# Conditioned mixing, split-precision attention and a quantised gated feed-forward block

A Trainium2 kernel in raw Bass, and a series of changes to it. Each change is traced through the code, then its result is given.

The kernel writes each engine's program by hand for SP, ACT, DVE, Pool and PE, with counted semaphores as the only order between engines. PE writes matmuls and transposes into the eight banks of `ps`, while ACT and DVE read those banks out, splitting float32 operands into high and low parts for `three_passes`. In the attention part, one counter `misc_ps` numbers every side job in `misc_order`, most of them in bank `MISC`, and `misc_used` counts the reads of all its items but the query, value and rank ones. The feed-forward part walks 11 units: ACT computes `silu`, and DVE or Pool multiplies it by the up projection into `hid` or `hidr`. The hidden values are then rounded in `pieces`, multiplied by `downT`, added to `x1T`, transposed back by `rows_back`, copied to `yst` and stored by SP.

## The inputs

The reference program's inputs, by name, type and shape:

~~~text
x: float32 [2, 1024, 256]
cond_1024: float32 [2, 256]
L0_cond_weight: float32 [1, 256, 256, 1]
L0_ffn_weight: float32 [256, 256]
L0_ffn_aux_weight1: float32 [256, 256]
L0_ffn_aux_weight2: float32 [256, 256]
L0_ffn_bias: float32 [256]
L1_cond_Wq1: float32 [256, 256]
L1_cond_bq1: float32 [256]
L1_cond_Wq2: float32 [256, 256]
L1_cond_bq2: float32 [256]
L1_cond_Wk1: float32 [256, 256]
L1_cond_bk1: float32 [256]
L1_cond_Wk2: float32 [256, 256]
L1_cond_bk2: float32 [256]
L1_cond_Wv: float32 [512, 256]
L1_cond_bv: float32 [256]
L1_cond_alpha: float32 []
L1_ffn_clip_x: float32 [1]
L1_ffn_clip_down: float32 [1]
L1_ffn_w_gate: float32 [704, 256]
L1_ffn_w_up: float32 [704, 256]
L1_ffn_w_down: float32 [256, 704]
~~~

## The kernel

This version passes the check below. Parts that the changes do not touch are left out, as marked.

~~~python
import math
from contextlib import ExitStack
import concourse.bass as bass
from concourse import mybir
P = 128
B, L, D, I = 2, 1024, 256, 704
DC = D // P
NQ = L // D
TOK = B * L
NT = TOK // P
TPB = L // P
HALF = 512
NH = TOK // HALF
NG = NH
IF = I // P
IREST = I - IF * P
IC = IF + 1
QMAX = 127.0
MAGIC = 1.5 * 2.0 ** 23
MIX_SCALE = 1.0 / math.sqrt(D)
ATT_SCALE = 1.0 / math.sqrt(D)
F32 = mybir.dt.float32
F32R = mybir.dt.float32r
BF16 = mybir.dt.bfloat16
ALU = mybir.AluOpType
ACT = mybir.ActivationFunctionType
X_AXIS = mybir.AxisListType.X
R_MAX = bass.bass_isa.ReduceOp.max
assert 2 * IREST == P and DC == 2 and B == 2
def misc_schedule():
# ... lines 31 to 34 left out
    extra[1].insert(0, ("rank", 0))
    for j, v in ((3, 12), (4, 13), (7, 14), (8, 15)):
        extra[j] = [("value", v)]
    extra[11], extra[12], extra[13] = [("gate", 0)], [("gate", 1)], [("up", 0)]
    order = []
    for j in range(NT):
        if j >= 3:
            order.append(("out", j - 3))
        order += extra.get(j, [])
    order += [("out", NT - 3), ("out", NT - 2), ("out", NT - 1), ("down", 0), ("down", 1), ("up", 1)]
    return extra, order
def build_block(nc, x, cond, mix_w, l0_w, l0_a1, l0_a2, l0_bias, wq1, bq1, wq2, bq2, wk1, bk1, wk2, bk2,
                wv, bv, alpha, clip_x, clip_down, w_gate, w_up, w_down, out):
    extra, misc_order = misc_schedule()
    misc_at = {item: n for n, item in enumerate(misc_order)}
    def misc_reads(item):
        return sum(i[0] not in ("query", "value", "rank") for i in misc_order[:misc_at[item] + 1])
    units = [(i, tp * L) for tp in range(B) for i in range(IF)] + [(IF, 0)]
    NU = len(units)
    POOL_UNITS = [1, 3, 5, 7, 9]
    ROWS_FIRST = 4
    WARM0 = 30
    AHEAD = 1
    def units_upto(u, on_pool):
        return sum((v in POOL_UNITS) == on_pool for v in range(u + 1))
    def sums(u):
        return 3 if u == 0 else 2 * (u + 1)
    pieces = [(0, 0, 1, "dve", "act"), (0, 1, 1, "pool", "act"), (0, 2, 1, "pool", "pool"),
              (0, 3, 1, "act", "act"), (0, 4, 1, "pool", "pool"), (0, IF, 1, "act", "pool"),
              (1, 0, 1, "dve", "act"), (1, 1, 1, "act", "act"), (1, 2, 1, "act", "act"),
              (1, 3, 2, "pool", "act"), (1, IF, 1, "act", "act"),
              (2, 0, 2, "pool", "pool"), (2, 2, 1, "dve", "act"), (2, 3, 1, "dve", "pool"),
              (2, 4, 1, "pool", "act"),
              (3, 0, 1, "pool", "act"), (3, 1, 2, "act", "pool"), (3, 3, 2, "pool", "act")]
    piece_turns = [("scale", 0), ("convert", 0), ("scale", 1), ("scale", 2), ("convert", 1), ("scale", 3),
                   ("convert", 2), ("convert", 3)]
    def upto(piece, stage, engine):
        return sum(q[stage] == engine for q in pieces[:pieces.index(piece) + 1])
    with ExitStack() as ctx:
        def sb(name, shape, dt, scope=ctx):
            return scope.enter_context(nc.sbuf_tensor(name, shape, dt))
        def sem(name):
            return ctx.enter_context(nc.semaphore(name))
        ident = sb("ident", [P, P], F32)
        identb = sb("identb", [P, P], BF16)
        ones = sb("ones", [P, P], F32)
# ... lines 81 to 86 left out
        VW = D + 2
# ... lines 88 to 93 left out
        downT = sb("downT", [P, IC, D], BF16)
        on_s = sb("on_s", [P, 2, D], F32)
        ybc = on_s
        tcol = sb("tcol", [P, NT], F32)
        amax = sb("amax", [P, NT], F32)
# ... lines 99 to 114 left out
        with ExitStack() as scope:
# ... lines 116 to 123 left out
            wk1s = sb("wk1s", [P, DC, D], F32, scope)
        a1T, wfT = x1T[:, NH - 1, :, 0:D], x1T[:, NH - 1, :, D:2 * D]
        a12 = a1
        wqT, wkT = wf, wl
# ... lines 128 to 135 left out
        with ExitStack() as scope:
            xh = sb("xh", [P, B, DC, NQ * D], F32R, scope)
            xl = sb("xl", [P, B, DC, NQ * D], F32R, scope)
            x1h = sb("x1h", [P, B, DC, L], F32R, scope)
            x1l = sb("x1l", [P, B, DC, L], F32R, scope)
# ... lines 141 to 149 left out
        with ExitStack() as scope:
            hid = sb("hid", [P, IF, TOK], F32, scope)
            hidr = sb("hidr", [P, L], F32, scope)
            hq = sb("hq", [P, IF, TOK], BF16, scope)
            hqr = sb("hqr", [P, L], BF16, scope)
            xq = sb("xq", [P, DC, TOK], BF16, scope)
            sil = sb("sil", [P, 4, L], F32, scope)
            upc = sb("upc", [P, 2, L], F32, scope)
        ps = ctx.enter_context(nc.psum_tensor("ps", [P, 8, HALF], F32))
        MISC = 7
        own_bank = {("out", NT - 1): 6, ("down", 0): 4, ("down", 1): 5, ("up", 1): 7}
        def attended(j):
            return ps[:, 6, (j % 2) * D:(j % 2 + 1) * D] if j < NT - 1 else ps[:, 3, 0:D]
        def probT_bank(j, a):
            return a + (4 if j < NT - 1 else 0)
        EARLY_V = 12
        cs = {}
        at = 0
        for name, n in (("ss", 4), ("s2", 4), ("rt", 4), ("r0", 4), ("t0", 4), ("dn", 4), ("ucol", 2), ("wbcol", 2),
# ... lines 169 to 176 left out
        def col(name, i=0, n=1):
            a = cs[name][0] + i
            return small[:, a:a + n]
        def flat(t):
            return t.rearrange("p a b -> p (a b)")
        ld_rows, ld_scal, ld_y, ld_mix = sem("ld_rows"), sem("ld_scal"), sem("ld_y"), sem("ld_mix")
# ... lines 183 to 212 left out
        pool_step, dve_step = sem("pool_step"), sem("dve_step")
        am_ready, ama_ready = sem("am_ready"), sem("ama_ready")
        scales_ready, xclip_ready = sem("scales_ready"), sem("xclip_ready")
        x0scaled_ready = sem("x0scaled_ready")
        ix_ready, xscaled_ready = sem("ix_ready"), sem("xscaled_ready")
        xq_ready, xq1_ready = sem("xq_ready"), sem("xq1_ready")
        gate_ps, up_ps, sil_ready, upc_ready = sem("gate_ps"), sem("up_ps"), sem("sil_ready"), sem("upc_ready")
        hid_dve, hid_pool = sem("hid_dve"), sem("hid_pool")
        hm_ready, hma_ready, ih_ready = sem("hm_ready"), sem("hma_ready"), sem("ih_ready")
        last_y_ready = sem("last_y_ready")
        scaled = {e: sem(f"scaled_{e}") for e in ("act", "pool")}
        clipped = {e: sem(f"clipped_{e}") for e in ("act", "pool")}
        hq_ready = {e: sem(f"hq_ready_{e}") for e in ("act", "pool")}
        yT_ps, yT_ready, y_ps, y_ready, stored = (sem("yT_ps"), sem("yT_ready"), sem("y_ps"), sem("y_ready"),
                                                  sem("stored"))
        def blocks(bank):
            return ps[:, bank, :].rearrange("p (c n) -> p c n", c=DC)
        def square(w):
            return w.rearrange("(c p) n -> p c n", p=P)
        def x_rows(b, c):
            return x[b].rearrange("(c p q) f -> c p (q f)", p=P, q=NQ)[c]
        def half(n):
            return slice((n % 2) * HALF, (n % 2 + 1) * HALF)
        def hidden(u):
            i, t = units[u]
            return hid[:, i, t:t + L] if i < IF else hidr[:]
        def piece_of(full, short, piece):
            n, i, count = piece[:3]
            s = slice(n * HALF, (n + 1) * HALF)
            return full[:, i:i + count, s] if i < IF else short[:, s]
        def multiplied(u):
            pool_has_it = u in POOL_UNITS
            return hid_pool if pool_has_it else hid_dve, units_upto(u, pool_has_it) + (not pool_has_it)
        block = ctx.enter_context(nc.Block())
        @block.sync
        def _(sp):
            sp.dma_start(wl[:], mix_w.rearrange("a (c p) n z -> p (a c) (n z)", p=P)).then_inc(ld_mix, 16)
            sp.dma_start(xn[:, 0, 0, :], x_rows(0, 0)).then_inc(ld_x[0][0], 16)
            sp.dma_start(a1[:], square(l0_a1)).then_inc(ld_a1, 16)
            sp.dma_start(wf[:], square(l0_w)).then_inc(ld_wf, 16)
            sp.dma_start(a2[:], square(l0_a2)).then_inc(ld_a2, 16)
            sp.dma_start(wq2s[:], square(wq2)).then_inc(ld_qk, 16)
            sp.dma_start(wk2s[:], square(wk2)).then_inc(ld_qk, 16)
            for c in range(DC):
                sp.dma_start(xn[:, 1, c, :], x_rows(1, c)).then_inc(ld_x[1][c], 16)
            sp.dma_start(wq1s[:], square(wq1)).then_inc(ld_q1, 16)
            sp.dma_start(wk1s[:], square(wk1)).then_inc(ld_q1, 16)
            sp.dma_start(wvf[:], wv.rearrange("(c p) n -> p c n", p=P)).then_inc(ld_v, 16)
            sp.wait_ge(g_ps, 1)
            sp.wait_ge(vec_ps, 1)
            for w, wn in ((w_gate, wgn), (w_up, wun)):
                sp.dma_start(wn[:, 0:IF, :], w[0:IF * P, :].rearrange("(c p) n -> p c n", p=P)).then_inc(ld_ffn, 16)
                for side in range(2):
                    sp.dma_start(wn[side * IREST:(side + 1) * IREST, IF, :], w[IF * P:I, :]).then_inc(ld_ffn, 16)
            sp.dma_start(wdn[:], w_down.rearrange("(c p) n -> p c n", p=P)).then_inc(ld_ffn, 16)
            for n in range(NH):
                b, q0 = n // 2, 2 * (n % 2)
                for oc in range(DC):
                    if n * DC + oc + 1 < NH * DC:
                        sp.wait_ge(y_ready, n * DC + oc + 1)
                    else:
                        sp.wait_ge(last_y_ready, 1)
                    sp.dma_start(out[b].rearrange("(c p q) f -> c p (q f)", p=P, q=NQ)[oc][:, q0 * D:(q0 + 2) * D],
                                 yst[:, n, oc, :]).then_inc(stored, 16)
            sp.wait_ge(stored, 16 * NH * DC)
        @block.scalar
        def _(act):
            act.dma_start(ybc[:], cond.partition_broadcast(P)).then_inc(ld_y, 16)
            act.dma_start(xn[:, 0, 1, :], x_rows(0, 1)).then_inc(ld_x[0][1], 16)
            act.wait_ge(ones_ready, 1)
            act.activation(col("junk"), ones[:, 0:1], ACT.Sqrt)
            def copy(dst, src, ready):
                act.activation(dst, src, ACT.Copy).then_inc(ready, 1)
            def row_norms():
                for k in range(0, B * DC, 2):
                    act.wait_ge(v_ready, k + 1)
                    act.activation(outT[:, 0, k * D:(k + 1) * D], wmix[:, k // DC, k % DC, :], ACT.Square,
                                   accum_out=col("ss", k)).then_inc(ss_ready, 1)
                act.wait_ge(s2_ready, 1)
                act.activation(col("rt", 0, 4), col("s2", 0, 4), ACT.Sqrt).then_inc(rt_ready, 1)
            def x_hi(b, c):
                act.wait_ge(ld_x[b][c], 16)
                copy(xh[:, b, c, :], xn[:, b, c, :], xh_ready)
            def mixT_hi(b):
                act.wait_ge(wT_ps, b + 1)
                copy(wTh[:, b], ps[:, 4 + b, :], wTh_ready)
            def mixed_hi(n):
                for c in range(DC):
                    act.wait_ge(ct_ps, n * DC + c + 1)
                    copy(cth[:, n % 2, c, :], ps[:, c, :], cth_ready)
            def layer0_out(n):
                for c in range(DC):
                    act.wait_ge(h_ps, n * DC + c + 1)
                    act.activation(x1T[:, n, c, :], ps[:, 2 + c, :], ACT.Tanh,
                                   bias=cols[:, C_BIAS + c:C_BIAS + c + 1]).then_inc(tanh_ready, 1)
                for c in range(DC):
                    act.wait_ge(x1T_ready, n * DC + c + 1)
                    copy(x1h[:, n // 2, c, half(n)], x1T[:, n, c, :], x1h_ready)
            row_norms()
            x_hi(0, 0)
# ... lines 313 to 342 left out
            def query_hi(g, c, src):
                act.activation(xh[:, g // 2, c, half(g)], src, ACT.Identity, bias=col("ucol", c)).then_inc(qh_ready, 1)
# ... lines 345 to 349 left out
            def value_hi(v, bank):
                copy(vh[:, v, :], ps[:, bank, 0:D], vh_ready)
            def softmax(j):
                act.wait_ge(nb_ready, j + 1)
                if j >= 2:
                    act.wait_ge(t_ps, 2 * (j - 1))
                if j >= 4:
                    act.wait_ge(o_ready, j - 3)
                act.activation(prob[:, j % 2, :], ps[:, 2 * (j % 2):2 * (j % 2) + 2, :], ACT.Exp,
                               bias=col("nb", j % 2), scale=ATT_SCALE,
                               accum_out=col("ls", j % 4)).then_inc(p_ready, 1)
            def probT_hi(j):
                for a in range(2):
                    act.wait_ge(t_ps, 2 * j + a + 1)
                    if j >= 2:
                        act.wait_ge(o_ps, j - 1)
                    copy(pth[:, j % 2, a * 4:(a + 1) * 4, :], ps[:, probT_bank(j, a), :], pth_ready)
            def out_hi(j):
                act.wait_ge(misc_ps, misc_at[("out", j)] + 1)
                act.wait_ge(rcol_ready, DC)
                for c in range(DC):
                    ins = act.activation(outT[:, c, j * P:(j + 1) * P], ps[:, own_bank.get(("out", j), MISC), c * P:(c + 1) * P], ACT.Identity,
                                         bias=col("rcol", c * B + j // TPB))
                ins.then_inc(misc_used, 1)
# ... lines 374 to 395 left out
            for j in range(1, NT):
# ... lines 397 to 400 left out
                if j >= 2:
                    softmax(j)
                for item in extra.get(j, []):
                    if item[0] != "rank":
                        extra_read(item)
            probT_hi(NT - 2)
            probT_hi(NT - 1)
            out_hi(NT - 3)
            act.activation(col("junk"), ones[:, 0:1], ACT.Silu)
            for item in misc_order[misc_at[("out", NT - 2)]:]:
                if item[0] == "out":
                    out_hi(item[1])
                else:
                    extra_read(item)
            def round_off(dst, src, clipped, count, ready):
                act.wait_ge(clipped, count)
                act.activation(dst, src, ACT.Identity, bias=-MAGIC).then_inc(ready, 1)
            def x_round(n):
                for c in range(DC):
                    s = slice(n * HALF, (n + 1) * HALF)
                    round_off(xq[:, c, s], outT[:, c, s], xclip_ready, n * DC + c + 1, xq_ready)
            act.wait_ge(ix_ready, 1)
            t = outT[:, 1, 0:HALF]
            act.activation(t, t, ACT.Identity, scale=col("ix"), bias=MAGIC).then_inc(x0scaled_ready, 1)
            x_round(0)
            x_round(1)
            act.wait_ge(scales_ready, 1)
            def silu(u, s=slice(0, L)):
                act.activation(sil[:, u % 4, s], flat(ps[:, 4 * (u % 2):4 * (u % 2) + 2, :])[:, s], ACT.Silu,
                               scale=gus[:, units[u][0]:units[u][0] + 1]).then_inc(sil_ready, 1)
            def up_copy(u):
                m, up_row = units_upto(u, True) - 1, IC + units[u][0]
                act.wait_ge(up_ps, sums(u))
                if m >= 2:
                    act.wait_ge(hid_pool, m - 1)
                act.activation(upc[:, m % 2, :], flat(ps[:, 4 * (u % 2) + 2:4 * (u % 2) + 4, :]), ACT.Copy,
                               scale=gus[:, up_row:up_row + 1]).then_inc(upc_ready, 1)
            for u in range(NU):
                if u == 0:
                    for a in range(2):
                        act.wait_ge(gate_ps, (1, sums(0))[a])
                        silu(0, slice(a * HALF, (a + 1) * HALF))
                    continue
                act.wait_ge(gate_ps, sums(u))
                if u >= 4:
                    act.wait_ge(*multiplied(u - 4))
                silu(u)
                if u - AHEAD in POOL_UNITS:
                    up_copy(u - AHEAD)
            def rows_out(n, ocs=range(DC)):
                for oc in ocs:
                    act.wait_ge(y_ps, n * DC + oc + 1)
                    copy(yst[:, n, oc, :], ps[:, 4 + 2 * (n % 2) + oc, :], y_ready)
            act.wait_ge(ih_ready, 1)
            for what, n in piece_turns:
                for q in [q for q in pieces if q[0] == n]:
                    t = piece_of(hid, hidr, q)
                    if what == "scale" and q[3] == "act":
                        act.activation(t, t, ACT.Identity, scale=col("ih"), bias=MAGIC).then_inc(scaled["act"], 1)
                    if what == "convert" and q[4] == "act":
                        round_off(piece_of(hq, hqr, q), t, clipped["act"], upto(q, 4, "act"), hq_ready["act"])
            for n in range(NH - 1):
                rows_out(n)
            rows_out(NH - 1, [0])
        @block.vector
        def _(dve):
            steps = [0]
            def link(ins):
                steps[0] += 1
                ins.then_inc(dve_step, 1)
                dve.wait_ge(dve_step, steps[0])
            def low(dst, src, hi, ready):
                dve.tensor_tensor(dst, src, hi.bitcast(F32), ALU.subtract).then_inc(ready, 1)
            dve.memset(ones[:], 1.0).then_inc(ones_ready, 1)
            dve.wait_ge(ld_y, 16)
# ... lines 476 to 505 left out
            def mixed_lo(n):
                for c in range(DC):
                    dve.wait_ge(cth_ready, n * DC + c + 1)
                    low(ctl[:, n % 2, c, :], ps[:, c, :], cth[:, n % 2, c, :], ctl_ready)
            def layer0_add(n):
                for c in range(DC):
                    dve.wait_ge(xT_ps, n * DC + c + 1)
                    dve.wait_ge(tanh_ready, n * DC + c + 1)
                    t = x1T[:, n, c, :]
                    dve.scalar_tensor_tensor(out=t, in0=ps[:, 4 + c, :], scalar=1.0, in1=t, op0=ALU.mult,
                                             op1=ALU.add, accum_out=col("xs", n * DC + c)).then_inc(x1T_ready, 1)
# ... lines 517 to 522 left out
            dve.wait_ge(qkT_ps, 2)
            dve.tensor_copy(flat(wkT[:]), ps[:, 7, :]).then_inc(wkT_ready, 1)
            layer0_add(0)
            dve.wait_ge(gh_ready, 1)
# ... lines 527 to 568 left out
            def rank_one_vectors():
                xs = col("xs", 0, 8).rearrange("p (b h c) -> p b h c", b=B, h=2)
                link(dve.tensor_tensor(col("xsum", 0, 4).rearrange("p (b c) -> p b c", b=B), xs[:, :, 0, :],
                                       xs[:, :, 1, :], ALU.add))
                for b in range(B):
                    into = [col(v, 0, 4).rearrange("p (c b) -> p c b", b=B)[:, :, b] for v in ("vx", "vc")]
                    dve.tensor_scalar(into[0], col("xsum", b * DC, DC), col("nap", b), None,
                                      ALU.mult).then_inc(vxc_ready, 1)
                    dve.tensor_scalar(into[1], cols[:, C_COND + b * DC:C_COND + (b + 1) * DC], col("coef", b), None,
                                      ALU.mult).then_inc(vxc_ready, 1)
            def query_lo(g, c, src):
                dve.wait_ge(qh_ready, g * DC + c + 1)
                dve.scalar_tensor_tensor(out=xl[:, g // 2, c, half(g)], in0=src, scalar=col("ucol", c),
                                         in1=xh[:, g // 2, c, half(g)].bitcast(F32), op0=ALU.add,
                                         op1=ALU.subtract).then_inc(ql_ready, 1)
# ... lines 584 to 588 left out
            def value_lo(v, bank):
                dve.wait_ge(vh_ready, v + 1)
                dve.tensor_scalar(tcol[:, v:v + 1], ps[:, bank, D:D + 1], col("bb0"), None, ALU.add)
                low(vl[:, v, :], ps[:, bank, 0:D], vh[:, v, :], vl_ready)
            def row_max(j):
                dve.wait_ge(s_ps, j + 1)
                if j >= 2:
                    dve.wait_ge(p_ready, j - 1)
                link(dve.tensor_reduce(col("mx", j % 2), flat(ps[:, 2 * (j % 2):2 * (j % 2) + 2, :]), X_AXIS, ALU.max))
                link(dve.tensor_tensor(col("m2", j % 2), col("mx", j % 2), tcol[:, j:j + 1], ALU.add))
                dve.tensor_scalar(col("nb", j % 2), col("m2", j % 2), tcol[:, j:j + 1], -ATT_SCALE, ALU.subtract,
                                  ALU.mult).then_inc(nb_ready, 1)
            def probT_lo(j):
                for a in range(2):
                    dve.wait_ge(pth_ready, 2 * j + a + 1)
                    low(flat(ptl[:, j % 2, a * 4:(a + 1) * 4, :]), ps[:, probT_bank(j, a), :],
                        flat(pth[:, j % 2, a * 4:(a + 1) * 4, :]), ptl_ready)
            def attention_out(j):
                dve.wait_ge(p_ready, j + 1)
                link(dve.reciprocal(col("rl", j % 2), col("ls", j % 4)))
                dve.wait_ge(o_ps, j + 1)
                if j >= 2:
                    dve.wait_ge(misc_ps, misc_at[("out", j - 2)] + 1)
                dve.tensor_scalar(on_s[:, j % 2, :], attended(j), col("rl", j % 2), None,
                                  ALU.mult).then_inc(o_ready, 1)
            def out_max(j):
                dve.wait_ge(misc_used, misc_reads(("out", j)))
                dve.tensor_reduce(amax[:, j:j + 1], outT[:, :, j * P:(j + 1) * P], mybir.AxisListType.XY, ALU.max,
                                  apply_absolute_value=True).then_inc(am_ready, 1)
            def ffn_weight_scales(k, part):
                dve.wait_ge(ld_ffn, 16 * 7)
                wn, at_col, n = ((wgn, 0, IC // 2), (wun, IC, IC // 2), (wdn, 2 * IC, DC // 2))[k]
                s = slice(at_col + part * n, at_col + (part + 1) * n)
                link(dve.tensor_reduce(wmax[:, s], wn[:, part * n:(part + 1) * n, :], X_AXIS, ALU.max,
                                       apply_absolute_value=True))
                link(dve.tensor_scalar(wsc[:, s], wmax[:, s], 1.0 / QMAX, None, ALU.mult))
                dve.reciprocal(winv[:, s], wsc[:, s]).then_inc(winv_ready, 1)
# ... lines 626 to 641 left out
                def extra_lo(item):
                    dve.wait_ge(misc_ps, misc_at[item] + 1)
                    if item[0] == "query":
                        query_lo(item[1], item[2], ps[:, MISC, :])
                    else:
                        value_lo(item[1], MISC)
# ... lines 648 to 687 left out
            dve.wait_ge(scales_ready, 1)
            def multiply(u, s=slice(0, L)):
                i, k = units[u][0], u % 2
                dve.scalar_tensor_tensor(out=hidden(u)[:, s], in0=flat(ps[:, 4 * k + 2:4 * k + 4, :])[:, s],
                                         scalar=gus[:, IC + i:IC + i + 1], in1=sil[:, u % 4, s], op0=ALU.mult,
                                         op1=ALU.mult).then_inc(hid_dve, 1)
            def hidden_max(u):
                dve.tensor_reduce(hmax[:, u:u + 1], hidden(u), X_AXIS, ALU.max,
                                  apply_absolute_value=True).then_inc(hm_ready, 1)
            due = []
            for u in range(NU):
# ... lines 699 to 701 left out
                if u == 0:
                    for a in range(2):
                        dve.wait_ge(sil_ready, a + 1)
                        dve.wait_ge(up_ps, (1, sums(0))[a])
                        multiply(0, slice(a * HALF, (a + 1) * HALF))
                else:
                    dve.wait_ge(sil_ready, u + 2)
                    dve.wait_ge(up_ps, sums(u))
                    multiply(u)
                for v in [u] + [v for v in due if v <= u - 1]:
# ... lines 712 to 723 left out
            def down_out(n):
                for c in range(DC):
                    dve.wait_ge(yT_ps, n * DC + c + 1)
                    t = x1T[:, n, c, :]
                    dve.scalar_tensor_tensor(out=t, in0=ps[:, 2 * (n % 2) + c, :], scalar=col("dsc", c), in1=t,
                                             op0=ALU.mult, op1=ALU.add).then_inc(yT_ready, 1)
            for n in range(NH):
                for q in pieces:
                    if q[0] != n:
                        continue
                    t = piece_of(hid, hidr, q)
                    if q[3] == "dve":
                        link(dve.tensor_scalar(t, t, col("ih"), MAGIC, ALU.mult, ALU.add))
                    else:
                        dve.wait_ge(scaled[q[3]], upto(q, 3, q[3]))
                    dve.tensor_scalar(t, t, MAGIC + QMAX, MAGIC - QMAX - 1.0, ALU.min,
                                      ALU.max).then_inc(clipped[q[4]], 1)
                if n == 0:
                    link(dve.tensor_scalar(col("dsc", 0, 2), wsc[:, 12:14], col("hs"), None, ALU.mult))
                if n >= 1:
                    down_out(n - 1)
            down_out(NH - 1)
            dve.wait_ge(y_ps, NH * DC)
            dve.tensor_copy(yst[:, NH - 1, DC - 1, :], ps[:, 4 + 2 * ((NH - 1) % 2) + DC - 1, :]).then_inc(last_y_ready, 1)
        @block.gpsimd
        def _(pool):
            pool.memset(ident[:], 0.0).then_inc(zeroed, 1)
            pool.wait_ge(zeroed, 1)
            pool.affine_select(out=ident[:], in_=ident[:], compare_op=ALU.not_equal, fill=1.0, base=0,
                               pattern=[[-1, P]], channel_multiplier=1).then_inc(ident_ready, 1)
            pool.wait_ge(ident_ready, 1)
            pool.tensor_copy(identb[:], ident[:]).then_inc(ident_ready, 1)
            vectors = [(0, cond.rearrange("b (c p) -> (b c) p", p=P))]
            vectors += [(at_row, v.rearrange("(c p) -> c p", p=P)) for at_row, v in
                        ((C_BIAS, l0_bias), (C_BQ1, bq1), (C_BK1, bk1), (C_BQ2, bq2), (C_BK2, bk2), (C_BV, bv))]
            def x_lo(b, c, ready):
                pool.wait_ge(xh_ready, DC * b + c + 1)
                pool.tensor_tensor(xl[:, b, c, :], xn[:, b, c, :], xh[:, b, c, :].bitcast(F32),
                                   ALU.subtract).then_inc(ready, 1)
# ... lines 763 to 770 left out
            def link(ins):
                steps[0] += 1
                ins.then_inc(pool_step, 1)
                pool.wait_ge(pool_step, steps[0])
            def x1_lo(n):
                for c in range(DC):
                    pool.wait_ge(x1h_ready, n * DC + c + 1)
                    pool.tensor_tensor(x1l[:, n // 2, c, half(n)], x1T[:, n, c, :],
                                       x1h[:, n // 2, c, half(n)].bitcast(F32), ALU.subtract).then_inc(x1l_ready, 1)
            for c in range(DC):
                x_lo(1, c, xl1_ready)
            for n in range(NH):
                x1_lo(n)
            for k, wn in enumerate((wgn, wun, wdn)):
# ... lines 785 to 798 left out
            pool.wait_ge(ix_ready, 1)
            second = [(c, slice(n * HALF, (n + 1) * HALF)) for n in range(2, NH) for c in range(DC)]
            for c, s in second:
                pool.tensor_scalar(outT[:, c, s], outT[:, c, s], col("ix"), MAGIC, ALU.mult,
                                   ALU.add).then_inc(xscaled_ready, 1)
            for m, (c, s) in enumerate(second):
                pool.wait_ge(xclip_ready, 2 * DC + m + 1)
                pool.tensor_scalar(xq[:, c, s], outT[:, c, s], -MAGIC, 1.0, ALU.add, ALU.mult).then_inc(xq1_ready, 1)
            for m, u in enumerate(POOL_UNITS):
                pool.wait_ge(sil_ready, u + 2)
                pool.wait_ge(upc_ready, m + 1)
                pool.tensor_tensor(hidden(u), upc[:, m % 2, :], sil[:, u % 4, :], ALU.mult).then_inc(hid_pool, 1)
            pool.wait_ge(hid_pool, len(POOL_UNITS))
            pool.wait_ge(hm_ready, NU + 1)
            pool.partition_all_reduce(col("hma"), col("hm"), P, R_MAX).then_inc(hma_ready, 1)
            pool.wait_ge(ih_ready, 1)
            for what, n in piece_turns:
                for q in [q for q in pieces if q[0] == n]:
                    t = piece_of(hid, hidr, q)
                    if what == "scale" and q[3] == "pool":
# ... lines 819 to 824 left out
        def _(pe):
            def square_T(bank, w):
                for i in range(DC):
                    for o in range(DC):
                        last = pe.transpose(ps[:, bank, i * D + o * P:i * D + (o + 1) * P], w[:, o, i * P:(i + 1) * P],
                                            ident[:])
                return last
            def square_mm(bank, aT, b):
                for m in range(DC):
                    for k in range(DC):
                        last = pe.matmul(ps[:, bank, m * D:(m + 1) * D], aT[:, k, m * P:(m + 1) * P], b[:, k, :],
                                         start=(k == 0), stop=(k == DC - 1))
                return last
            def keep_warm(bank, n):
                for _ in range(n):
                    pe.matmul(ps[:, bank, :], identb[:], gateT[:, 0, 0:HALF], start=True, stop=True)
            def three_passes(dst, operands, before=None):
                passes = [p for ah, al, bh, bl in operands for p in ((ah, bh), (ah, bl), (al, bh))]
                for n, (a, b) in enumerate(passes):
                    if before:
                        before(n)
                    last = pe.matmul(dst, a, b, start=(n == 0), stop=(n == len(passes) - 1))
                return last
# ... lines 848 to 903 left out
            pe.wait_ge(ld_rows, 16 * 7)
            pe.transpose(ps[:, 6, 0:16], rows[:], ident[0:16, 0:16]).then_inc(rowsT_ps, 1)
            square_mm(3, wfT, a12).then_inc(m_ps, 1)
            pe.wait_ge(ld_qk, 32)
# ... lines 908 to 937 left out
            def query(g, c, bank):
                b = g // 2
                pe.wait_ge(x1l_ready, DC * (g + 1))
                return three_passes(ps[:, bank, :], [(gh[:, k, c * P:(c + 1) * P], gl[:, k, c * P:(c + 1) * P],
                                                      x1h[:, b, k, half(g)], x1l[:, b, k, half(g)])
                                                     for k in range(DC)])
            pe.wait_ge(ctl_ready, DC * NH)
            pe.wait_ge(gl_ready, 1)
            for c in range(DC):
# ... lines 947 to 949 left out
            def value(v, bank):
                b, t = v // TPB, slice((v % TPB) * P, (v % TPB + 1) * P)
                if v % 4 == 0:
                    pe.wait_ge(x1l_ready, DC * (v // 4 + 1))
                return three_passes(ps[:, bank, 0:VW], [(x1h[:, b, k, t], x1l[:, b, k, t], wvh[:, k, :], wvl[:, k, :])
                                                        for k in range(DC)])
            def scores(j):
# ... lines 957 to 960 left out
                if j < 2:
                    pe.wait_ge(tanh_ready, DC * NH)
                else:
                    pe.wait_ge(p_ready, j - 1)
# ... lines 965 to 970 left out
            def prob_T(j):
                pe.wait_ge(p_ready, j + 1)
                for a in range(2):
# ... lines 974 to 977 left out
                    for k in range(4):
                        last = pe.transpose(ps[:, probT_bank(j, a), k * P:(k + 1) * P],
                                            prob[:, j % 2, (4 * a + k) * P:(4 * a + k + 1) * P], ident[:])
                    last.then_inc(t_ps, 1)
            def attend(j):
# ... lines 983 to 988 left out
                def before(n):
                    if n == 12:
                        pe.wait_ge(ptl_ready, 2 * j + 2)
                three_passes(attended(j),
                             [(pth[:, j % 2, k, :], ptl[:, j % 2, k, :], vh[:, b * TPB + k, :], vl[:, b * TPB + k, :])
                              for k in range(TPB)], before).then_inc(o_ps, 1)
            def misc_turn(item):
                if misc_at[item] == 0:
                    pe.wait_ge(vl_ready, EARLY_V - 2)
                    return
                kind, *at_ = [i for i in misc_order[:misc_at[item]] if i not in own_bank][-1]
                if kind == "query":
                    pe.wait_ge(ql_ready, DC * at_[0] + at_[1] + 1)
                elif kind == "value":
                    pe.wait_ge(vl_ready, at_[0] + 1)
                elif kind == "rank":
                    pe.wait_ge(rcol_ready, DC)
                else:
                    pe.wait_ge(misc_used, misc_reads((kind, *at_)))
            def out_T(j):
                if ("out", j) not in own_bank:
                    misc_turn(("out", j))
                pe.wait_ge(o_ready, j + 1)
                for c in range(DC):
                    last = pe.transpose(ps[:, own_bank.get(("out", j), MISC), c * P:(c + 1) * P], on_s[:, j % 2, c * P:(c + 1) * P], ident[:])
                last.then_inc(misc_ps, 1)
            def ffn_weight_T(kind, c):
                k = {"gate": 0, "up": 1, "down": 2}[kind]
                pe.wait_ge(w8_ready, {"gate": IC, "up": 2 * IC, "down": 2 * IC + DC}[kind])
                dst = ps[:, own_bank.get((kind, c), MISC), :].bitcast(BF16)
                for i in range(IC):
                    if k < 2:
                        m = P if i < IF else IREST
                        last = pe.transpose(dst[:, i * P:i * P + m], w8[k][0:m, i * D + c * P:i * D + (c + 1) * P],
                                            identb[0:m, 0:m])
                    elif i < IF:
                        last = pe.transpose(dst[:, i * P:(i + 1) * P], w8[k][:, c * I + i * P:c * I + (i + 1) * P],
                                            identb[:])
                    else:
                        pe.transpose(dst[:, i * P:(i + 1) * P], w8[k][:, (c + 1) * I - P:(c + 1) * I], identb[:])
                        last = pe.transpose(dst[0:IREST, i * P:(i + 1) * P], w8[k][:, (c + 1) * I - IREST:(c + 1) * I],
                                            identb[:])
                return last
            def do_extra(item):
                if own_bank.get(item, MISC) == MISC:
                    misc_turn(item)
                if item[0] == "query":
                    last = query(item[1], item[2], MISC)
                elif item[0] == "value":
                    last = value(item[1], MISC)
                elif item[0] == "rank":
                    last = rank_columns()
                else:
                    last = ffn_weight_T(*item)
                last.then_inc(misc_ps, 1)
            for v in range(EARLY_V):
# ... lines 1045 to 1047 left out
                if v == 2:
                    pe.wait_ge(x1T_ready, DC * NH)
                if v in (4, 8):
                    scores(v // 4 - 1)
# ... lines 1052 to 1054 left out
            def rank_columns():
                pe.wait_ge(vxc_ready, 2 * B)
                for m in range(DC):
                    for k in range(DC):
                        for n, (w, v) in enumerate(((wvf[:, DC + k, :], "vx"), (wvf[:, k, :], "vc"))):
                            last = pe.matmul(ps[:, MISC, 2 * m:2 * m + 2], w[:, m * P:(m + 1) * P], col(v, k * B, B),
                                             start=(k == 0 and n == 0), stop=(k == DC - 1 and n == 1))
                return last
            for j in range(1, NT):
                if j >= 2:
                    scores(j)
                if j >= 3:
                    out_T(j - 3)
                items = extra.get(j, [])
                if j >= 2:
                    attend(j - 2)
# ... lines 1071 to 1084 left out
            def ffn_half(u, g, a):
                i, t0 = units[u]
                k = u % 2
                for side in range(1 if i < IF else 2):
# ... lines 1089 to 1092 left out
                    for c in range(DC):
                        last = pe.matmul(ps[lo:lo + m, 4 * k + 2 * g + a, :], (gateT, upT)[g][:, c, i * P:i * P + m],
                                         xq[:, c, t:t + HALF], start=(c == 0), stop=(c == DC - 1))
                return last.then_inc(up_ps if g else gate_ps, 1)
            def up_read(u):
                return (upc_ready, units_upto(u, True)) if u in POOL_UNITS else multiplied(u)
# ... lines 1099 to 1105 left out
            def gate(u):
                pe.wait_ge(sil_ready, u)
                for a in range(2):
                    ffn_half(u, 0, a)
            gate(2)
            for u in range(2, NU):
# ... lines 1112 to 1114 left out
                for a in range(2):
                    ffn_half(u, 1, a)
            pe.wait_ge(sil_ready, NU)
            keep_warm(4, 36)
            def down(n):
                b = n // 2
                if n == 0:
                    pe.wait_ge(*up_read(NU - 1))
                def product(i, c):
                    dst = ps[:, 2 * (n % 2) + c, :]
                    if i < IF:
                        return pe.matmul(dst, downT[:, i, c * P:(c + 1) * P], hq[:, i, n * HALF:(n + 1) * HALF],
                                         start=(i == 0), stop=False)
                    side = slice(b * IREST, (b + 1) * IREST)
                    return pe.matmul(dst, downT[side, IF, c * P:(c + 1) * P], hqr[side, half(n)], start=False,
                                     stop=True).then_inc(yT_ps, 1)
                def piece_ready(i):
                    q = [q for q in pieces if q[:2] == (n, i)]
                    if q:
                        pe.wait_ge(hq_ready[q[0][4]], upto(q[0], 4, q[0][4]))
                if n == 0:
                    for i in range(IC):
                        piece_ready(i)
                        for c in range(DC):
                            product(i, c)
                else:
                    for c in range(DC):
                        if n >= 2:
                            pe.wait_ge(yT_ready, (n - 2) * DC + c + 1)
                        for i in range(IC):
                            if c == 0:
                                piece_ready(i)
                            product(i, c)
            def rows_back(n):
                pe.wait_ge(yT_ready, DC * (n + 1))
                for oc in range(DC):
                    if n >= 2:
                        pe.wait_ge(y_ready, (n - 2) * DC + oc + 1)
                    for k in range(2):
                        for c in range(DC):
                            s = k * D + oc * P
                            last = pe.transpose(ps[:, 4 + 2 * (n % 2) + oc, k * D + c * P:k * D + (c + 1) * P],
                                                x1T[:, n, c, s:s + P], ident[:])
                    last.then_inc(y_ps, 1)
            down(0)
            down(1)
            rows_back(0)
            down(2)
            rows_back(1)
            down(3)
            rows_back(2)
            rows_back(3)
INPUTS = ["x", "cond_1024", "L0_cond_weight", "L0_ffn_weight", "L0_ffn_aux_weight1", "L0_ffn_aux_weight2",
# ... lines 1168 to 1170 left out
def kernel(**inputs):
# ... lines 1172 to 1176 left out
    for name in INPUTS:
# ... lines 1178 to 1181 left out
        args.append(nc.dram_tensor(f"in_{name}", a.shape, mybir.dt.from_np(a.dtype), kind="ExternalInput").ap())
    args.append(nc.dram_tensor("result", (B, L, D), F32, kind="ExternalOutput").ap())
# ... lines 1184 to 1187 left out
~~~

## The check

Each version is built for the chip and then run in the instruction-level simulator with its race detector on. The run must end, and the outputs must be finite and agree with the reference within bounds. A version can fail by a data race (a PSUM bank conflict among them), a semaphore race, a deadlock, NaN or inf, wrong values, a read of memory that it has not written, or a refusal by the build. The simulator fills memory that was never written with NaN and refuses most reads of bytes that still belong to an earlier tile.

## Change 1, to the kernel above

~~~diff
--- before.py
+++ after.py
@@ -156,6 +156,8 @@
             sil = sb("sil", [P, 4, L], F32, scope)
             upc = sb("upc", [P, 2, L], F32, scope)
         ps = ctx.enter_context(nc.psum_tensor("ps", [P, 8, HALF], F32))
+        def last_y(oc, k):
+            return ps[:, oc if k else 4 + 2 * ((NH - 1) % 2) + oc, 0:D]
         MISC = 7
         own_bank = {("out", NT - 1): 6, ("down", 0): 4, ("down", 1): 5, ("up", 1): 7}
         def attended(j):
@@ -219,7 +221,7 @@
         gate_ps, up_ps, sil_ready, upc_ready = sem("gate_ps"), sem("up_ps"), sem("sil_ready"), sem("upc_ready")
         hid_dve, hid_pool = sem("hid_dve"), sem("hid_pool")
         hm_ready, hma_ready, ih_ready = sem("hm_ready"), sem("hma_ready"), sem("ih_ready")
-        last_y_ready = sem("last_y_ready")
+        last_y_ready = [sem(f"last_y_ready{oc}") for oc in range(DC)]
         scaled = {e: sem(f"scaled_{e}") for e in ("act", "pool")}
         clipped = {e: sem(f"clipped_{e}") for e in ("act", "pool")}
         hq_ready = {e: sem(f"hq_ready_{e}") for e in ("act", "pool")}
@@ -268,13 +270,16 @@
             for n in range(NH):
                 b, q0 = n // 2, 2 * (n % 2)
                 for oc in range(DC):
-                    if n * DC + oc + 1 < NH * DC:
+                    rows_of = out[b].rearrange("(c p q) f -> c p (q f)", p=P, q=NQ)[oc]
+                    if n < NH - 1:
                         sp.wait_ge(y_ready, n * DC + oc + 1)
-                    else:
-                        sp.wait_ge(last_y_ready, 1)
-                    sp.dma_start(out[b].rearrange("(c p q) f -> c p (q f)", p=P, q=NQ)[oc][:, q0 * D:(q0 + 2) * D],
-                                 yst[:, n, oc, :]).then_inc(stored, 16)
-            sp.wait_ge(stored, 16 * NH * DC)
+                        sp.dma_start(rows_of[:, q0 * D:(q0 + 2) * D], yst[:, n, oc, :]).then_inc(stored, 16)
+                        continue
+                    for k in range(2):
+                        sp.wait_ge(last_y_ready[oc], k + 1)
+                        sp.dma_start(rows_of[:, (q0 + k) * D:(q0 + k + 1) * D],
+                                     yst[:, n, oc, k * D:(k + 1) * D]).then_inc(stored, 16)
+            sp.wait_ge(stored, 16 * ((NH - 1) * DC + 2 * DC))
         @block.scalar
         def _(act):
             act.dma_start(ybc[:], cond.partition_broadcast(P)).then_inc(ld_y, 16)
@@ -447,8 +452,8 @@
                 silu(u)
                 if u - AHEAD in POOL_UNITS:
                     up_copy(u - AHEAD)
-            def rows_out(n, ocs=range(DC)):
-                for oc in ocs:
+            def rows_out(n):
+                for oc in range(DC):
                     act.wait_ge(y_ps, n * DC + oc + 1)
                     copy(yst[:, n, oc, :], ps[:, 4 + 2 * (n % 2) + oc, :], y_ready)
             act.wait_ge(ih_ready, 1)
@@ -461,7 +466,9 @@
                         round_off(piece_of(hq, hqr, q), t, clipped["act"], upto(q, 4, "act"), hq_ready["act"])
             for n in range(NH - 1):
                 rows_out(n)
-            rows_out(NH - 1, [0])
+            for k in range(2):
+                act.wait_ge(y_ps, (NH - 1) * DC + k + 1)
+                copy(yst[:, NH - 1, 0, k * D:(k + 1) * D], last_y(0, k), last_y_ready[0])
         @block.vector
         def _(dve):
             steps = [0]
@@ -743,8 +750,9 @@
                 if n >= 1:
                     down_out(n - 1)
             down_out(NH - 1)
-            dve.wait_ge(y_ps, NH * DC)
-            dve.tensor_copy(yst[:, NH - 1, DC - 1, :], ps[:, 4 + 2 * ((NH - 1) % 2) + DC - 1, :]).then_inc(last_y_ready, 1)
+            for k in range(2):
+                dve.wait_ge(y_ps, (NH - 1) * DC + 2 + k + 1)
+                dve.tensor_copy(yst[:, NH - 1, 1, k * D:(k + 1) * D], last_y(1, k)).then_inc(last_y_ready[1], 1)
         @block.gpsimd
         def _(pool):
             pool.memset(ident[:], 0.0).then_inc(zeroed, 1)
@@ -1151,11 +1159,14 @@
                     if n >= 2:
                         pe.wait_ge(y_ready, (n - 2) * DC + oc + 1)
                     for k in range(2):
+                        dst = last_y(oc, k) if n == NH - 1 else ps[:, 4 + 2 * (n % 2) + oc, k * D:(k + 1) * D]
                         for c in range(DC):
                             s = k * D + oc * P
-                            last = pe.transpose(ps[:, 4 + 2 * (n % 2) + oc, k * D + c * P:k * D + (c + 1) * P],
-                                                x1T[:, n, c, s:s + P], ident[:])
-                    last.then_inc(y_ps, 1)
+                            last = pe.transpose(dst[:, c * P:(c + 1) * P], x1T[:, n, c, s:s + P], ident[:])
+                        if n == NH - 1:
+                            last.then_inc(y_ps, 1)
+                    if n < NH - 1:
+                        last.then_inc(y_ps, 1)
             down(0)
             down(1)
             rows_back(0)
~~~

The change splits the last `rows_back` into four half-width groups addressed by `last_y`, each with its own `y_ps` increment, copy and store, tracked by one `last_y_ready` semaphore per `oc`. Two things are to be checked: whether banks 0 and 1 of `ps` have been fully read before the last transposes write them, and whether each `y_ps` count awaited by ACT and DVE names the group then copied.

For `n == NH - 1`, which is 3, `last_y(oc, k)` names banks 6 and 7 for k = 0 and banks 0 and 1 for k = 1. The products of `down(2)` are the earlier contents of banks 0 and 1, since `down(3)` uses 2 and 3. DVE reads them in `down_out(2)`. `pe.wait_ge(yT_ready, DC * (n + 1))` asks for 8, which is every increment the four `down_out` calls make, so both banks have been read. Banks 6 and 7 held `rows_back(1)`, and the waits on `y_ready` for 3 and 4 cover their copies.

Three earlier `rows_back` calls leave `y_ps` at 6. The last call adds (oc, k) = (0,0), (0,1), (1,0), (1,1) as 7, 8, 9 and 10. ACT awaits 7 and 8, and DVE awaits 9 and 10, each for that same group. The Trainium skill's TensorE page says MATMULs complete in program order, so each count names its group.

The groups use banks 6, 0, 7 and 1, so PE never writes a bank being copied. SP's ten stores make 160, the count awaited on `stored`.

Verdict: it passes the check.

Result: the version passed the check.

## Change 2, on top of change 1

~~~diff
--- before.py
+++ after.py
@@ -430,8 +430,8 @@
             x_round(0)
             x_round(1)
             act.wait_ge(scales_ready, 1)
-            def silu(u, s=slice(0, L)):
-                act.activation(sil[:, u % 4, s], flat(ps[:, 4 * (u % 2):4 * (u % 2) + 2, :])[:, s], ACT.Silu,
+            def silu(u):
+                act.activation(sil[:, u % 4, :], flat(ps[:, 4 * (u % 2):4 * (u % 2) + 2, :]), ACT.Silu,
                                scale=gus[:, units[u][0]:units[u][0] + 1]).then_inc(sil_ready, 1)
             def up_copy(u):
                 m, up_row = units_upto(u, True) - 1, IC + units[u][0]
@@ -441,19 +441,14 @@
                 act.activation(upc[:, m % 2, :], flat(ps[:, 4 * (u % 2) + 2:4 * (u % 2) + 4, :]), ACT.Copy,
                                scale=gus[:, up_row:up_row + 1]).then_inc(upc_ready, 1)
             for u in range(NU):
-                if u == 0:
-                    for a in range(2):
-                        act.wait_ge(gate_ps, (1, sums(0))[a])
-                        silu(0, slice(a * HALF, (a + 1) * HALF))
-                    continue
                 act.wait_ge(gate_ps, sums(u))
                 if u >= 4:
                     act.wait_ge(*multiplied(u - 4))
                 silu(u)
                 if u - AHEAD in POOL_UNITS:
                     up_copy(u - AHEAD)
-            def rows_out(n):
-                for oc in range(DC):
+            def rows_out(n, ocs=range(DC)):
+                for oc in ocs:
                     act.wait_ge(y_ps, n * DC + oc + 1)
                     copy(yst[:, n, oc, :], ps[:, 4 + 2 * (n % 2) + oc, :], y_ready)
             act.wait_ge(ih_ready, 1)
~~~

The change computes `silu` for unit 0 in one full-width activation instead of two halves, and gives `rows_out` back its `ocs` argument. Two things are to be checked: whether the single `gate_ps` wait at `sums(0)` covers both halves that `silu(0)` reads, and whether every `sil_ready` count awaited by DVE, Pool and PE is reached and stands for the unit the waiter needs.

`sums(0)` is 3. The version it starts from waited on `gate_ps` for 1 before the first half of unit 0 and for 3 before the second. The loop now waits for 3 and then reads both halves, so it meets both conditions and this place holds. The default `ocs=range(DC)` leaves `rows_out` with the same range.

`IF` is 5 and `B` is 2, so `NU` is 11. Unit 0 used to increment `sil_ready` twice, for a total of 12; now each unit does so once, for a total of 11. `pe.wait_ge(sil_ready, NU)` asks for 11, and Pool's last wait, at u = 9, also asks for 11. On DVE, `dve.wait_ge(sil_ready, u + 2)` at u = 10 asks for 12.

After `silu(10)` ACT runs `up_copy(9)` and moves on to `ih_ready`; no further `silu` exists. DVE therefore stays in front of `multiply(10)`. `hid_dve` stops at 6, while `down(0)` on PE awaits 7 through `up_read(NU - 1)`. `hidden_max(10)` is never issued, so Pool stays at `pool.wait_ge(hm_ready, NU + 1)`. The kernel deadlocks.

Verdict: it deadlocks.

Result: the version deadlocked.

~~~text
DeadlockException: Deadlock detected!
simulate(): machine quiescent with 29 timeline(s) still parked — deadlock:
  core 0 I-1176: parked on SemWait { wait: SyncWait { sync_type: semaphore, id: 194, ant_name: Some("sil_ready"), wait_mode: sem_ge_imm, wait_value: Some(12), wait_reg: None }, receive_overhead_ns: 11 }
  core 0 I-1399: parked on SemWait { wait: SyncWait { sync_type: semaphore, id: 198, ant_name: Some("hm_ready"), wait_mode: sem_ge_imm, wait_value: Some(12), wait_reg: None }, receive_overhead_ns: 35 }
  core 0 I-1401: parked on DeviceAcquire { device: Engine { engine: Pool, component: WAIT_STAGE }, role: OTHER, parts: DeviceParts { mask: 65535, mode: 0 } }
  core 0 I-1402: parked on DeviceAcquire { device: Engine { engine: Pool, component: WAIT_STAGE }, role: OTHER, parts: DeviceParts { mask: 65535, mode: 0 } }
[cut]
~~~

## Change 3, to the kernel above

~~~diff
--- before.py
+++ after.py
@@ -805,7 +805,7 @@
                 pool.wait_ge(xclip_ready, 2 * DC + m + 1)
                 pool.tensor_scalar(xq[:, c, s], outT[:, c, s], -MAGIC, 1.0, ALU.add, ALU.mult).then_inc(xq1_ready, 1)
             for m, u in enumerate(POOL_UNITS):
-                pool.wait_ge(sil_ready, u + 2)
+                pool.wait_ge(sil_ready, u + 1)
                 pool.wait_ge(upc_ready, m + 1)
                 pool.tensor_tensor(hidden(u), upc[:, m % 2, :], sil[:, u % 4, :], ALU.mult).then_inc(hid_pool, 1)
             pool.wait_ge(hid_pool, len(POOL_UNITS))
@@ -1006,11 +1006,10 @@
                 else:
                     pe.wait_ge(misc_used, misc_reads((kind, *at_)))
             def out_T(j):
-                if ("out", j) not in own_bank:
-                    misc_turn(("out", j))
+                misc_turn(("out", j))
                 pe.wait_ge(o_ready, j + 1)
                 for c in range(DC):
-                    last = pe.transpose(ps[:, own_bank.get(("out", j), MISC), c * P:(c + 1) * P], on_s[:, j % 2, c * P:(c + 1) * P], ident[:])
+                    last = pe.transpose(ps[:, MISC, c * P:(c + 1) * P], on_s[:, j % 2, c * P:(c + 1) * P], ident[:])
                 last.then_inc(misc_ps, 1)
             def ffn_weight_T(kind, c):
                 k = {"gate": 0, "up": 1, "down": 2}[kind]
@@ -1030,7 +1029,7 @@
                                             identb[:])
                 return last
             def do_extra(item):
-                if own_bank.get(item, MISC) == MISC:
+                if item not in own_bank:
                     misc_turn(item)
                 if item[0] == "query":
                     last = query(item[1], item[2], MISC)
~~~

The change lowers Pool's `sil_ready` wait by one, sends every `out_T` through `misc_turn` into bank `MISC`, and calls `misc_turn` in `do_extra` only for items outside `own_bank`. Two things are to be checked: whether `out_hi` reads each `("out", j)` from the bank `out_T` writes, and whether `("up", 1)` writes bank 7 only after that bank's previous contents have been read.

`NT` is 16, and `own_bank` still maps `("out", NT - 1)` to bank 6. `out_hi(15)` on ACT reads `ps[:, own_bank.get(("out", j), MISC), c * P:(c + 1) * P]`, so it reads columns 0 to 255 of bank 6. `out_T(15)` on PE now writes `ps[:, MISC, c * P:(c + 1) * P]`, which is bank 7. The last printed writer of those bank 6 columns before that read is `attend(14)`, through `attended(14)`. ACT thus copies the unnormalised, untransposed attention of block 14 into `outT[:, c, 1920:2048]`. DVE read those columns before `o_ready` reached 15 and `out_T(15)` awaits 16, so the read is ordered and simply takes wrong data.

`("up", 1)` is in `own_bank`, so it loses its `misc_turn`. `misc_order` puts `("out", 15)` three places earlier, and its new `misc_turn` awaits the read of `("out", 14)`, the same item. Bank 7 is protected in that order. Pool's lowered `sil_ready` wait stands beside `upc_ready`, raised by `up_copy(u)`, which ACT's strict FIFO takes after `silu(u)`.

Block 15 enters `amax` and `xq` wrong, and the output with it.

Verdict: it gives wrong values.

Result: the version gave wrong values.

~~~text
output 0 (2, 1024, 256): relative error 3.376e-01 (under 2e-2 is asked for); farthest at (1, 747, 222): -1377.0948486328125 for 3828.281494140625
~~~

## Change 4, to the kernel above

~~~diff
--- before.py
+++ after.py
@@ -425,8 +425,8 @@
             x_round(0)
             x_round(1)
             act.wait_ge(scales_ready, 1)
-            def silu(u, s=slice(0, L)):
-                act.activation(sil[:, u % 4, s], flat(ps[:, 4 * (u % 2):4 * (u % 2) + 2, :])[:, s], ACT.Silu,
+            def silu(u):
+                act.activation(sil[:, u % 4, :], flat(ps[:, 4 * (u % 2):4 * (u % 2) + 2, :]), ACT.Silu,
                                scale=gus[:, units[u][0]:units[u][0] + 1]).then_inc(sil_ready, 1)
             def up_copy(u):
                 m, up_row = units_upto(u, True) - 1, IC + units[u][0]
@@ -436,11 +436,6 @@
                 act.activation(upc[:, m % 2, :], flat(ps[:, 4 * (u % 2) + 2:4 * (u % 2) + 4, :]), ACT.Copy,
                                scale=gus[:, up_row:up_row + 1]).then_inc(upc_ready, 1)
             for u in range(NU):
-                if u == 0:
-                    for a in range(2):
-                        act.wait_ge(gate_ps, (1, sums(0))[a])
-                        silu(0, slice(a * HALF, (a + 1) * HALF))
-                    continue
                 act.wait_ge(gate_ps, sums(u))
                 if u >= 4:
                     act.wait_ge(*multiplied(u - 4))
~~~

The change removes the special case for unit 0 in the ACT loop, so `silu(0)` runs once over the full length and increments `sil_ready` once. Two things are to be checked: whether the `sil_ready` increments from `NU` calls satisfy the DVE and Pool waits up to the last unit, and whether `gate_ps` at `sums(0)` guarantees both gate halves of unit 0.

`units` holds `B * IF + 1` entries, so `NU` is 11. The kernel above gave unit 0 two `sil_ready` increments and every other unit one, 12 in all. The edited loop calls `silu(u)` once per unit, 11 in all, so the count after `silu(u)` is u + 1. DVE still asks for u + 2 through `dve.wait_ge(sil_ready, u + 2)`. For u = 1 to 9 the next unit's `silu` supplies the missing count, and Pool's last wait, 11 at u = 9, is supplied by `silu(10)`. At u = 10 DVE asks for 12, and no unit 11 exists.

`sums(0)` is 3, and the removed branch waited on `gate_ps` for 1 and then for 3 before its two halves. One wait for 3 implies both, so the second place holds.

ACT leaves its loop for `act.wait_ge(ih_ready, 1)` and has no `silu` left. DVE stands before `multiply(10)`, with `hid_dve` at 6: two for unit 0 and one each for 2, 4, 6 and 8. `down(0)` on PE awaits 7. `hidden_max(10)` is never issued, which holds Pool at `hm_ready`. Nothing can move again.

Verdict: it deadlocks.

Result: the version deadlocked.

~~~text
DeadlockException: Deadlock detected!
simulate(): machine quiescent with 29 timeline(s) still parked — deadlock:
  core 0 I-1170: parked on SemWait { wait: SyncWait { sync_type: semaphore, id: 194, ant_name: Some("sil_ready"), wait_mode: sem_ge_imm, wait_value: Some(12), wait_reg: None }, receive_overhead_ns: 11 }
  core 0 I-1391: parked on SemWait { wait: SyncWait { sync_type: semaphore, id: 198, ant_name: Some("hm_ready"), wait_mode: sem_ge_imm, wait_value: Some(12), wait_reg: None }, receive_overhead_ns: 35 }
  core 0 I-1393: parked on DeviceAcquire { device: Engine { engine: Pool, component: WAIT_STAGE }, role: OTHER, parts: DeviceParts { mask: 65535, mode: 0 } }
  core 0 I-1394: parked on DeviceAcquire { device: Engine { engine: Pool, component: WAIT_STAGE }, role: OTHER, parts: DeviceParts { mask: 65535, mode: 0 } }
[cut]
~~~
